# A change to a kernel

A Trainium2 kernel in raw Bass for eight cores. Each change is traced through the code before it is run; then its result is given, and at the end why.

## The kernel

This version passes the check below. Parts that the changes do not touch are left out, as marked.

~~~python
from contextlib import ExitStack
import numpy as np
import concourse.bass as bass
from concourse import mybir
F32 = mybir.dt.float32
F32R = mybir.dt.float32r
ALU = mybir.AluOpType
ACT = mybir.ActivationFunctionType
AX_X = mybir.AxisListType.X
NCORES = 8
P = 128
BATCHES, NQ, D = 32, 56, 128
NK, KD = 1500, 96
HEADS = 16
NE, HID = 8, 512
B = BATCHES // NCORES
TILES = 2
TP = B * NQ // TILES
TOK = B * NQ
HD = D // HEADS
QUADS = 4
QH = HEADS // QUADS
# ... lines 23 to 25 left out
KEY_COLS = {"wk": D, "ident": P}
QUERY_COLS = {"wq": D, "bq": 1, "head_mask": HEADS, "quad_mask": QH, "wv": D}
LATER_COLS = {"gate_in": 2, "bo": D, "wo": D, "wg": NE, "bg": NE, "b1": NU, "b2": D, "lower": NE * NE}
def columns(table):
    at, found = 0, {}
    for name, width in table.items():
# ... lines 32 to 37 left out
def gated_xattn_moe(nc, x, ctxT_in, key_in, query_in, later_in, W1, W2, out):
    CR = KD + 1
    SCALE = float(HD) ** -0.5
    LN_EPS, GATE_EPS = 1e-5, 1e-12
    EULER = float(np.e)
    KT = 12
    KP = NK // KT
    GT = 4
    NG = KT // GT
    CK = GT * KP
    HQ = HEADS * NQ
    HALF = HQ // 2
    QN = QH * NQ
    SR = 3 * QR
    KS = SR + 1
    MT = HQ // P
    MN = MT * NG
    MH = -(-HALF // P)
    PAIRS = HEADS // 2
    PQ = 2 * NQ
    VW = 32
# ... lines 59 to 81 stand in the diff
    LOGITS_STEP, GATES_STEP, BIAS_STEP = 3, 18, 20
    HIDDEN_STEPS = (7, 10, 13, 16, 21)
    CTX_STEPS = (6, 9, 12)
    GW = SL * TP
    GATE_STEPS = 16
    assert KT * KP == NK and MT * P == HQ and TILES * TP == TOK and TP == 2 * NQ
    with ExitStack() as stack:
        def sb(name, shape, dt=F32):
            return stack.enter_context(nc.sbuf_tensor(name, shape, dt))
        def psum(name, shape):
# ... lines 92 to 99 stand in the diff
        query_w = sb("query_w", [P, QUERY_W])
        later = sb("later", [P, LATER_W])
        def part_of(packed, table, name):
            return packed[:, table[name][0]:table[name][1]]
        wk_rows, ident = part_of(key_w, KEY_AT, "wk")[0:CR], part_of(key_w, KEY_AT, "ident")
        wq, bq_c, head_mask, quad_mask, wv = (part_of(query_w, QUERY_AT, n) for n in QUERY_COLS)
        wv_rows = wv[0:CR]
        gate_in, bo_b, wo, wg, bg_b, b1_cols, b2_rows, lower = (
            part_of(later, LATER_AT, n) for n in LATER_COLS)
        gate_tanh = sb("gate_tanh", [P, 2])
        bo_gated = sb("bo_gated", [TP, D])
        minus_half = sb("minus_half", [TP, TILES])
        ln_eps_c = sb("ln_eps_c", [TP, TILES])
        euler = sb("euler", [TP, NE])
        zero = sb("zero", [P, 1])
        x_nat = sb("x_nat", [TP, TILES, D])
        xn = sb("xn", [TP, TILES, D])
# ... lines 117 to 126 left out
        q_h = [sb(f"q_h{k}", [P, HEADS, NQ], F32R) for k in range(2)]
        q_quad = [sb(f"q_quad{k}", [P, QUADS, QN], F32R) for k in range(2)]
        ctx_gelu = sb("ctx_gelu", [P, NE * GW])
        ctxT = [ctx_gelu[0:CR, k * NK:(k + 1) * NK].rearrange("c (t p) -> c t p", p=KP) for k in range(2)]
        ctx_h = sb("ctx_h", [CR, 2, CK], F32R)
        ctx_l = sb("ctx_l", [CR, 2, CK], F32R)
        wk_h = sb("wk_h", [CR, D], F32R)
        wk_l = sb("wk_l", [CR, D], F32R)
        key_h = [sb(f"key_h{k}", [P, KT, KP], F32R) for k in range(2)]
        key_l = [sb(f"key_l{k}", [P, KT, KP], F32R) for k in range(2)]
        keys = sb("keys", [P, 2, QUADS, KT, KP], F32R)
        select = key_l[1][:].rearrange("p t k -> p (t k)")[:, 0:5 * QUADS * QR].rearrange(
            "p (g k r) -> p g k r", g=QUADS, k=5)
        part_max = sb("part_max", [P, MT, NG])
        key_full = sb("key_full", [P, NG, CK])
        neg_max = sb("neg_max", [P, MT, P - SR], F32R)
# ... lines 143 to 145 left out
        val = [val_all[0:KP, k] for k in range(2)]
        prob_all = sb("prob_all", [P, SLOTS, HQ])
        prob = [prob_all[0:KP, k] for k in range(SLOTS)]
# ... lines 149 to 151 left out
        heads = sb("heads", [TP, D])
        headsT = sb("headsT", [P, TP])
        x_bo = sb("x_bo", [TP, TILES, D])
        x1 = sb("x1", [TP, TILES, D])
        xn2 = sb("xn2", [TP, D])
# ... lines 157 to 162 left out
        x_out = sb("x_out", [TP, TILES, D])
# ... lines 164 to 177 left out
        ctx_part = [sem(f"ctx_part{g}") for g in range(NG)]
# ... lines 179 to 182 left out
        k_part_copied = [sem(f"k_part{g}_copied") for g in range(NG)]
# ... lines 184 to 209 left out
        q_h_ready = sem("q_h_ready")
# ... lines 211 to 216 left out
        first_h_ready = sem("first_h_ready")
        k_full_ready = sem("k_full_ready")
        k_h_ready = sem("k_h_ready")
        k_l_ready = sem("k_l_ready")
        max_scored = sem("max_scored")
        max_reduced = sem("max_reduced")
# ... lines 223 to 226 left out
        val_copied = sem("val_copied")
        scored = sem("scored")
        exp_done = sem("exp_done")
# ... lines 230 to 236 left out
        projected = sem("projected")
        x_bo_ready = sem("x_bo_ready")
        x1_ready = sem("x1_ready")
        x2_transposed = sem("x2_transposed")
        x2T_ready = sem("x2T_ready")
        logits_done = sem("logits_done")
        gate_step = sem("gate_step")
        gate_exp = sem("gate_exp")
        gates_transposed = sem("gates_transposed")
        gates_copied = sem("gates_copied")
        biases_done = sem("biases_done")
        biases_added = sem("biases_added")
        hidden_done = sem("hidden_done")
        hidden_kept = sem("hidden_kept")
# ... lines 251 to 256 stand in the diff
        steps = {}
# ... lines 258 to 274 stand in the diff
            for g, step in enumerate(VALUE_STEPS.get(b, ())):
                steps[b, step].append(("value", b + 1, g))
        for b, step, name in ((2, ACC_STEP, "acc"), (2, HEADS_STEP, "heads"), (2, PROJECT_STEP, "project"),
                              (2, TOKENS_STEP, "tokens"), (3, LOGITS_STEP, "logits"), (3, GATES_STEP, "gates"),
                              (3, BIAS_STEP, "biases")):
            steps[b, step].append((name,))
        def jobs_after(u):
            return steps[units[u][0], u % STEPS]
        order = [("key", 0, 0), ("key", 0, 1)] + FRONT
        for u in range(len(units)):
# ... lines 285 to 291 stand in the diff
        def rows_of(b):
            return 2 * (b + 1)
        def read_of(job):
            if job[0] == "key":
                return k_full_ready, NG * job[1] + job[2] + 1
            if job[0] == "value":
                return val_copied, NG * job[1] + job[2] + 1
            if job[0] == "row":
                return rows_placed, 2 * job[1] + job[2] + 1
# ... lines 301 to 306 stand in the diff
            if job[0] not in ("max", "select"):
                bank = FRONT_BANKS.get(job, "misc")
                bank_wait[job] = (q_mix_copied, 2) if job == ("key", 1, 1) else bank_read[bank]
                bank_read[bank] = read_of(job)
# ... lines 311 to 331 stand in the diff
            def load_ctx(b):
                if b >= 2:
                    sp.wait_ge(k_projected, NG * (b - 1))
                    sp.wait_ge(val_done, NG * (b - 1))
                sp.dma_start(ctxT[b % 2][0:KD], ctxT_in[b][0:KD].rearrange("c (t p) -> c t p", p=KP)
                             ).then_inc(ctx_loaded[b % 2], 16)
            def load_ctx_ones(k):
                sp.dma_start(ctxT[k][KD:CR], ctxT_in[k][KD:CR].rearrange("c (t p) -> c t p", p=KP)
                             ).then_inc(ctx_ones_loaded, 16)
            def copy_key_rows(b, g, tiles, copied):
                for n, part in enumerate((key_h[b % 2], key_l[b % 2], key_h[b % 2])):
                    sp.dma_start(keys[n * QR:(n + 1) * QR, b % 2, g, tiles].bitcast(F32),
                                 part[g * QR:(g + 1) * QR, tiles].bitcast(F32)).then_inc(copied, 16)
            def copy_keys(b):
                sp.wait_ge(k_l_ready, NG * (b + 1))
# ... lines 347 to 354 left out
            for g in range(NG):
                sp.dma_start(ctxT[0][0:KD, GT * g:GT * g + GT],
                             ctxT_in[0][0:KD, g * CK:(g + 1) * CK].rearrange("c (t p) -> c t p", p=KP)
# ... lines 358 to 364 left out
            for k, first in ((0, 2), (1, 0), (1, 2)):
                sp.dma_start(keys[SR:KS, k, first:first + 2].bitcast(F32), keys[SR:KS, 0, 0:2].bitcast(F32)
                             ).then_inc(ones_copied, 16)
            for g in range(NG):
# ... lines 369 to 383 left out
                sp.wait_ge(summed, NE * (t + 1))
                sp.dma_start(out[:, t], x_out[:, t]).then_inc(out_stored, 16)
            sp.wait_ge(out_stored, 16 * TILES)
        @block.gpsimd
        def _(pool):
            def root(n, tiles):
                pool.wait_ge(ln_var[n], tiles.stop)
                nc.gpsimd.tensor_tensor(out=var_eps[n][:, tiles], in0=mean_var[n][:, tiles, 1], in1=ln_eps_c[:, tiles],
                                        op=ALU.add).then_inc(ln_eps[n], 1)
                pool.wait_ge(ln_eps[n], tiles.stop if n else 1)
                nc.gpsimd.tensor_tensor(out=rstd[n][:, tiles], in0=var_eps[n][:, tiles], in1=minus_half[:, tiles],
                                        op=ALU.pow).then_inc(ln_rstd[n], 1)
            def spread_heads(b, n):
# ... lines 397 to 403 stand in the diff
                    in1=head_mask[:, heads8].rearrange("p (h a) -> p h a", a=1).to_broadcast([P, HEADS // 2, NQ]),
                    op=ALU.mult).then_inc(q_h_ready, 1)
            def spread_quads(b):
                tokens = slice(b * NQ, (b + 1) * NQ)
                if b >= 2:
                    pool.wait_ge(scored, units_of(b - 2))
                else:
                    pool.wait_ge(q_mix_copied, QUADS // 2)
                for g in range(QUADS):
                    last = nc.gpsimd.tensor_tensor(
                        out=q_quad[b % 2][0:3 * QR, g].rearrange("p (h q) -> p h q", q=NQ),
                        in0=q_mix[:, g:g + 1, tokens].to_broadcast([3 * QR, QH, NQ]),
                        in1=quad_mask[0:3 * QR].rearrange("p (h a) -> p h a", a=1).to_broadcast([3 * QR, QH, NQ]),
                        op=ALU.mult)
                last.then_inc(q_quad_ready, 1)
            def gate_exponentials(t):
                pool.wait_ge(gate_step, GATE_STEPS * t + 3)
                nc.gpsimd.tensor_tensor(out=lexp[:], in0=euler[:], in1=logit[:], op=ALU.pow).then_inc(gate_exp, 1)
            def value_ones(k):
                nc.gpsimd.memset(val[k][:, :, :, HD * 2:VC], 1.0).then_inc(val_ones_ready, 1)
            def split_high(b, g):
                i = NG * b + g
                pool.wait_ge(k_full_ready, i + 1)
                if b >= 2 and g == 0:
                    for n in range(b == 2, 2):
# ... lines 429 to 435 stand in the diff
            def split_low(b, g):
                i = NG * b + g
                tiles = slice(GT * g, GT * g + GT)
                if b == 0:
                    pool.wait_ge(first_h_ready, g + 1)
                    pool.wait_ge(k_full_ready, i + 1)
                else:
                    pool.wait_ge(k_h_ready, i - NG + 1)
                nc.gpsimd.tensor_tensor(out=key_l[b % 2][:, tiles].rearrange("c t p -> c (t p)"),
                                        in0=key_full[:, i % NG],
                                        in1=key_h[b % 2][:, tiles].rearrange("c t p -> c (t p)").bitcast(F32),
                                        op=ALU.subtract).then_inc(k_l_ready, 1)
            def ctx_low(b, g):
                i = NG * (b - 2) + g
                pool.wait_ge(ctx_h_ready, i + 1)
                if i >= 2:
                    pool.wait_ge(k_projected, 2 * NG + i - 1)
# ... lines 453 to 472 left out
            for g in range(1, NG):
# ... lines 474 to 476 left out
            for g in range(NG):
                split_high(1, g)
                split_low(1, g)
            nc.gpsimd.tensor_tensor(out=wk_h[:], in0=wk_rows, in1=zero[0:CR].to_broadcast([CR, D]), op=ALU.add
# ... lines 481 to 491 left out
            for g in range(1, NG):
# ... lines 493 to 502 left out
            for g in range(1, NG):
# ... lines 504 to 508 left out
            nc.gpsimd.tensor_tensor(out=x_bo[:], in0=x_nat[:],
                                    in1=bo_gated[:].rearrange("p (a d) -> p a d", a=1).to_broadcast([TP, TILES, D]),
# ... lines 511 to 516 left out
        def _(act):
            act.dma_start(key_w[:], key_in).then_inc(key_w_loaded, 16)
            act.dma_start(query_w[:], query_in).then_inc(query_w_loaded, 16)
            def key_job(b, g):
                i = NG * b + g
                bank = bank_of(("key", b, g))
                act.wait_ge(k_projected, i + 1)
                if b == 0:
                    nc.scalar.activation(key_h[0][:, GT * g:GT * g + GT],
                                         bank[:, 0:CK].rearrange("c (t p) -> c t p", p=KP),
                                         ACT.Copy).then_inc(first_h_ready, 1)
                else:
                    act.wait_ge(k_l_ready, i - NG + 1)
                nc.scalar.activation(key_full[:, i % NG], bank[:, 0:CK], ACT.Copy).then_inc(k_full_ready, 1)
            def row_job(b, n):
                first, end = ((0, MH), (MH, MT))[n]
# ... lines 533 to 535 left out
                nc.scalar.activation(q_quad[b % 2][SR:KS].rearrange("p g n -> p (g n)")[:, first * P:end * P],
                                     misc_ps[0:KS - SR, 0:(end - first) * P], ACT.Copy).then_inc(rows_placed, 1)
            def round_ctx(b, g):
                i = NG * (b - 2) + g
                act.wait_ge(ctx_loaded[b % 2], 16 * ((b + 1) // 2))
                if i >= 2:
                    act.wait_ge(k_projected, 2 * NG + i - 1)
                nc.scalar.activation(ctx_h[:, i % 2], ctxT[b % 2][:, GT * g:GT * g + GT].rearrange("c t p -> c (t p)"),
                                     ACT.Copy).then_inc(ctx_h_ready, 1)
            def value_job(b, g):
                act.wait_ge(val_done, NG * b + g + 1)
                nc.scalar.activation(val[b % 2][:, GT * g:GT * g + GT, :, 0:2 * HD],
                                     bank_of(("value", b, g))[0:KP].rearrange("k (t p d) -> k t p d", t=GT, d=2 * HD),
                                     ACT.Copy).then_inc(val_copied, 1)
# ... lines 550 to 557 left out
            def do(job):
                if job[0] == "key":
                    key_job(*job[1:])
                elif job[0] == "value":
                    value_job(*job[1:])
                elif job[0] == "row" and job[1] >= 1:
# ... lines 564 to 573 left out
            act.wait_ge(q_copied, 1)
            nc.scalar.activation(q_round[:], q_full[:], ACT.Copy).then_inc(q_rounded, 1)
            for job in FRONT:
                if job == ("select",):
                    act.wait_ge(q_selected, 1)
                    for a in range(QUADS // 2):
                        nc.scalar.activation(q_mix[:, 2 * a:2 * a + 2],
                                             scores_ps[0:SR, a, 0:2 * TOK].rearrange("p (g q) -> p g q", g=2),
                                             ACT.Copy).then_inc(q_mix_copied, 1)
                do(job)
            act.wait_ge(later_loaded, 16)
            nc.scalar.activation(gate_tanh[:], gate_in, ACT.Tanh).then_inc(tanh_ready, 1)
            for u, (b, t, n) in enumerate(units):
                step = u % STEPS
# ... lines 588 to 600 stand in the diff
                act.wait_ge(hidden_kept, 2 * n + 2)
                nc.scalar.activation(gelu[0][:, 2 * n:2 * n + 2], gelu[0][:, 2 * n:2 * n + 2], ACT.Gelu
                                     ).then_inc(gelu_done, 1)
            def gelu_second(e):
                if e % 2:
                    act.wait_ge(hidden_kept, NE + e // 2 + 1)
                    nc.scalar.activation(gelu[1][:, e], gelu[1][:, e], ACT.Gelu).then_inc(gelu_done, 1)
                else:
                    act.wait_ge(hidden_done, NE + e + 1)
                    for sl in range(SL):
                        units = slice(sl * TP, (sl + 1) * TP)
                        ins = nc.scalar.activation(gelu[1][:, e, units], hidden_bank(1, e)[:, units],
                                                   ACT.Gelu, bias=b1_cols[:, SL * e + sl:SL * e + sl + 1])
                    ins.then_inc(gelu_done, 1)
            for n in range(NE // 2):
                gelu_pair(n)
            for e in range(NE):
                gelu_second(e)
        @block.vector
        def _(dve):
            def norm_stats(n, t, src):
                nc.vector.bn_stats(stats[n][:, t], src).then_inc(ln_stats[n], 1)
                dve.wait_ge(ln_stats[n], t + 1)
                nc.vector.bn_aggr(mean_var[n][:, t], stats[n][:, t]).then_inc(ln_var[n], 1)
            def norm_apply(n, t, dst, src):
                dve.wait_ge(ln_rstd[n], t + 1 if n else 1)
# ... lines 627 to 643 stand in the diff
                    dve.wait_ge(neg_zeros_ready, 1)
                nc.vector.tensor_reduce(neg_max[:, first:end, 0], part_max[:, first:end], AX_X, ALU.max, negate=True
                                        ).then_inc(neg_max_ready, 1)
            def place_row(n):
                first, end = ((0, MH), (MH, MT))[n]
                dve.wait_ge(max_transposed, n + 1)
                nc.vector.tensor_copy(q_quad[0][SR:KS].rearrange("p g n -> p (g n)")[:, first * P:end * P],
                                      misc_ps[0:KS - SR, 0:(end - first) * P]).then_inc(rows_placed, 1)
            def do(job):
                if job[0] == "max":
                    max_job(*job[1:])
                elif job[0] == "row" and job[1] == 0:
                    place_row(job[2])
            def finish_acc():
                dve.wait_ge(pv_done, len(units))
                half = slice((B - 1) % 2 * NQ, ((B - 1) % 2 + 1) * NQ)
# ... lines 660 to 679 left out
            def residual(t):
                dve.wait_ge(projected, t + 1)
                dve.wait_ge(x_bo_ready, 1)
                nc.vector.scalar_tensor_tensor(out=x1[:, t], in0=misc_ps[0:TP, 0:D], scalar=gate_tanh[0:TP, 0:1],
# ... lines 684 to 689 left out
            def gate(t, i):
# ... lines 691 to 699 left out
                elif i == 1:
                    ins = nc.vector.reduce_max(lmax[:], logit[:], AX_X)
                elif i == 2:
                    ins = nc.vector.tensor_scalar(logit[:], logit[:], lmax[:], None, ALU.subtract)
                elif i == 3:
                    dve.wait_ge(gate_exp, t + 1)
                    ins = nc.vector.reduce_sum(lsum[:], lexp[:], AX_X)
                elif i == 4:
                    ins = nc.vector.reciprocal(lmax[:], lsum[:])
                elif i == 5:
                    ins = nc.vector.tensor_scalar(gates, lexp[:], lmax[:], None, ALU.mult)
                elif i in (6, 7):
# ... lines 712 to 715 left out
                elif i == 8:
                    ins = nc.vector.tensor_tensor(cmp_eq[:], cmp_eq[:],
                                                  lower[0:TP].rearrange("p (e f) -> p e f", f=NE), ALU.mult)
                elif i == 9:
                    ins = nc.vector.tensor_tensor(cmp_gt[:], cmp_gt[:], cmp_eq[:], ALU.add)
                elif i == 10:
                    ins = nc.vector.reduce_sum(rank[:], cmp_gt[:], AX_X)
                elif i == 11:
                    ins = nc.vector.scalar_tensor_tensor(out=gates, in0=rank[:], scalar=TOP - 0.5, in1=gates,
                                                         op0=ALU.is_lt, op1=ALU.mult)
                elif i == 12:
                    ins = nc.vector.reduce_sum(lsum[:], gates, AX_X)
                elif i == 13:
                    ins = nc.vector.tensor_scalar(lsum[:], lsum[:], GATE_EPS, None, ALU.max)
                elif i == 14:
# ... lines 731 to 737 left out
            def add_biases(t):
                dve.wait_ge(biases_done, t + 1)
                nc.vector.tensor_tensor(x_out[:, t], misc_ps[0:TP, 0:D], x1[:, t], ALU.add).then_inc(biases_added, 1)
# ... lines 741 to 750 left out
            def keep_hidden(t, e):
                dve.wait_ge(hidden_done, NE * t + e + 1)
                bank = hidden_bank(t, e)
                nc.vector.tensor_tensor(gelu[t][:, e].rearrange("p (s q) -> p s q", s=SL),
                                        bank[:, 0:GW].rearrange("p (s q) -> p s q", s=SL),
                                        b1_cols[:, SL * e:SL * e + SL].rearrange("p (s a) -> p s a", a=1)
                                        .to_broadcast([P, SL, TP]), ALU.add).then_inc(hidden_kept, 1)
            def first_key_ones(g):
                nc.vector.memset(keys[SR:KS, 0, g].bitcast(F32), 1.0).then_inc(first_ones_ready, 1)
# ... lines 760 to 765 left out
            for t in range(TILES):
                norm_apply(0, t, xn[:, t], x_nat[:, t])
            dve.wait_ge(key_w_loaded, 16)
            nc.vector.tensor_copy(ident_r[:], ident).then_inc(ident_ready, 1)
            dve.wait_ge(q_projected, 1)
            nc.vector.tensor_scalar(q_full[:], scores_ps[:, 0, 0:TOK], bq_c, None, ALU.add).then_inc(q_copied, 1)
            dve.wait_ge(q_copied, 1)
            heads8 = slice(0, HEADS // 2)
            nc.vector.tensor_tensor(
                q_h[0][:, heads8, :],
                q_full[:, 0:NQ].rearrange("p (a q) -> p a q", a=1).to_broadcast([P, HEADS // 2, NQ]),
                head_mask[:, heads8].rearrange("p (h a) -> p h a", a=1).to_broadcast([P, HEADS // 2, NQ]),
                ALU.mult).then_inc(first_heads_ready, 1)
            for job in FRONT:
# ... lines 780 to 786 stand in the diff
                for job in jobs_after(u):
                    do(job)
                if b == 2:
                    if step == ACC_STEP:
                        denominators(0)
                        normalise(0)
                    if step == HEADS_STEP:
                        copy_headsT(0)
                    if step == PROJECT_STEP:
                        residual(0)
                    if step == PROJECT_STEP + 3:
                        norm_apply(1, 0, xn2[:], x1[:, 0])
                    if step == TOKENS_STEP:
                        copy_tokens(0)
                if b == 3:
                    if step > LOGITS_STEP and step % 2 == 0:
                        i = 3 * (step - LOGITS_STEP - 1) // 2
                        for i in range(i, min(GATE_STEPS, i + 3)):
                            gate(0, i)
                    if step == GATES_STEP:
                        copy_gates(0)
                    if step == BIAS_STEP:
                        add_biases(0)
                    if step in HIDDEN_STEPS:
                        keep_hidden(0, HIDDEN_STEPS.index(step))
# ... lines 812 to 841 left out
        def _(pe):
            mm = nc.tensor.matmul
# ... lines 844 to 847 left out
            def key_job(b, g):
                bank = claim(("key", b, g))
                if b == 0:
                    pe.wait_ge(ctx_part[g], 16)
                    if g == 0:
                        pe.wait_ge(ctx_ones_loaded, 32)
                elif b == 1 and g == 0:
                    pe.wait_ge(ctx_loaded[1], 16)
                if b < 2:
                    mm(bank[:, 0:CK], wk_rows, ctxT[b % 2][:, GT * g:GT * g + GT], start=True, stop=True
                       ).then_inc(k_projected, 1)
                else:
                    i = NG * (b - 2) + g
                    pe.wait_ge(wk_l_ready, 1)
                    pe.wait_ge(ctx_h_ready, i + 1)
                    mm(bank[:, 0:CK], wk_h[:], ctx_h[:, i % 2], start=True, stop=False)
                    mm(bank[:, 0:CK], wk_l[:], ctx_h[:, i % 2], start=False, stop=False)
# ... lines 865 to 888 stand in the diff
                bank = claim(("row", b, n))
                pe.wait_ge(neg_max_ready, 2 * b + n + 1)
                if b == n == 0:
                    pe.wait_ge(ident_ready, 1)
                first, end = ((0, MH), (MH, MT))[n]
                for m in range(first, end):
                    last = mm(bank[0:P - SR, (m - first) * P:(m - first + 1) * P], neg_max[:, m], ident_r[:],
                              start=True, stop=True)
                last.then_inc(max_transposed, 1)
            def value_job(b, g):
                bank = claim(("value", b, g))
                if (b, g) == (0, 0):
                    pe.wait_ge(query_w_loaded, 16)
                if b >= 2 and g == 0:
                    pe.wait_ge(ctx_loaded[b % 2], 16 * ((b + 1) // 2))
                for t in range(GT):
                    last = mm(bank[0:KP, t * D:(t + 1) * D], ctxT[b % 2][:, GT * g + t], wv_rows,
                              start=True, stop=True)
                last.then_inc(val_done, 1)
            def select_quads():
                pe.wait_ge(select_ready, 1)
                pe.wait_ge(q_split, 1)
                pe.wait_ge(*read_of(("key", 0, 1)))
                for g in range(QUADS):
                    place = scores_ps[0:SR, g // 2, (g % 2) * TOK:(g % 2 + 1) * TOK]
                    mm(place, select[:, g, 0:3].rearrange("p k r -> p (k r)"), q_round[:],
                       start=True, stop=False)
                    last = mm(place, select[:, g, 2:5].rearrange("p k r -> p (k r)"), q_low[:],
                              start=False, stop=True)
                last.then_inc(q_selected, 1)
            def score_unit(u):
                b, t, n = units[u]
                if b == 0 and n == 0 and t % GT == 0:
                    pe.wait_ge(k_part_copied[t // GT], 16 * 3 * QUADS // 2)
                if t == 0:
                    if b or n:
                        pe.wait_ge(*keys_copied(b, n))
                    if n == 0:
                        pe.wait_ge(q_quad_ready, b + 1)
                    if u == 0:
                        pe.wait_ge(first_ones_ready, 2)
                        pe.wait_ge(*read_of(("key", 1, 1)))
# ... lines 931 to 947 stand in the diff
                for j in range(J):
                    last = mm(pv_ps[VW * j:VW * j + VC, r * PQ:(r + 1) * PQ], val[b % 2][:, t, J * r + j, :],
                              prob_of(u)[:, j * PQ:(j + 1) * PQ], start=(t == 0 and r == 0), stop=(t == KT - 1),
                              skip_group_check=True)
                last.then_inc(pv_done, 1)
            def transpose_acc(t):
                pe.wait_ge(acc_copied, 2 * t + 2)
                if t == 0:
                    claim(("acc",))
                else:
                    pe.wait_ge(biases_added, 1)
                for n in range(2 * R):
                    last = nc.tensor.transpose(misc_ps[0:TP, n * P:(n + 1) * P], acc[:, n // 2, n % 2], ident)
                last.then_inc(acc_transposed, 1)
# ... lines 962 to 966 left out
            def project(t):
# ... lines 968 to 970 left out
                mm(misc_ps[0:TP, 0:D], headsT[:], wo, start=True, stop=True).then_inc(projected, 1)
# ... lines 972 to 976 left out
            def make_logits(t):
# ... lines 978 to 980 left out
                mm(misc_ps[0:TP, 0:NE], x2T[:, t * TP:(t + 1) * TP], wg, start=True, stop=True).then_inc(logits_done, 1)
            def transpose_gates(t):
                pe.wait_ge(gate_step, GATE_STEPS * (t + 1))
                if t == 0:
                    claim(("gates",))
                nc.tensor.transpose(misc_ps[0:NE, 0:TP], gates_all[:, t], ident[0:TP, 0:TP]
                                    ).then_inc(gates_transposed, 1)
            def weigh_biases(t):
                pe.wait_ge(gates_copied, t + 1)
                if t == 0:
                    claim(("biases",))
                mm(misc_ps[0:TP, 0:D], gatesT[:, t * TP:(t + 1) * TP], b2_rows[0:NE], start=True, stop=True
                   ).then_inc(biases_done, 1)
            def hidden(t, e):
# ... lines 995 to 1004 stand in the diff
                    elif e >= 4:
                        pe.wait_ge(gelu_done, NE // 2 + e - 3)
                    elif e >= 2:
                        pe.wait_ge(summed, e + 1)
                bank = hidden_bank(t, e)
                for sl in range(SL):
                    last = mm(bank[:, sl * TP:(sl + 1) * TP], w1[:, e, sl * P:(sl + 1) * P],
                              x2T[:, t * TP:(t + 1) * TP], start=True, stop=True)
                last.then_inc(hidden_done, 1)
            def second(k):
                t, e = k // NE, k % NE
# ... lines 1016 to 1024 stand in the diff
                              w2[:, e, sl * D:(sl + 1) * D], start=(sl == 0), stop=(sl == SL - 1))
                last.then_inc(multiplied, 1)
            pe.wait_ge(warm_ready, 1)
            for i in range(3):
                mm(misc_ps[:, 0:448], warm[:, 0:P], warm[:, 0:448], start=True, stop=True)
            pe.wait_ge(key_w_loaded, 16)
            key_job(0, 0)
            pe.wait_ge(ln_done[0], 2)
            for t in range(TILES):
                last = nc.tensor.transpose(misc_ps[:, t * TP:(t + 1) * TP], xn[:, t], ident[0:TP, 0:TP])
            last.then_inc(xn_transposed, 1)
            key_job(0, 1)
            pe.wait_ge(xnT_copied, 1)
            pe.wait_ge(query_w_loaded, 16)
            mm(scores_ps[:, 0, 0:TOK], wq, xnT[:], start=True, stop=True).then_inc(q_projected, 1)
            def do(job):
                if job[0] == "key":
                    key_job(*job[1:])
                elif job[0] == "value":
                    value_job(*job[1:])
                elif job[0] == "max":
                    max_job(*job[1:])
                elif job[0] == "row":
                    row_job(*job[1:])
                elif job[0] == "select":
                    select_quads()
                elif job[0] == "acc":
                    transpose_acc(0)
                elif job[0] == "heads":
                    transpose_heads(0)
                elif job[0] == "project":
                    project(0)
                elif job[0] == "tokens":
                    transpose_tokens(0)
                elif job[0] == "logits":
                    make_logits(0)
                elif job[0] == "gates":
                    transpose_gates(0)
                elif job[0] == "biases":
                    weigh_biases(0)
            for job in FRONT:
                do(job)
            for u, (b, t, n) in enumerate(units):
                score_unit(u)
                for v in weighed_after(u):
                    value_unit(v)
                for job in jobs_after(u):
                    do(job)
# ... lines 1073 to 1079 stand in the diff
            hidden(0, NE - 1)
            transpose_heads(1)
            second(0)
            project(1)
            second(1)
            second(2)
            second(3)
            transpose_tokens(1)
            second(4)
            make_logits(1)
            for e in range(NE):
                hidden(1, e)
                if e + 5 < NE:
                    second(e + 5)
# ... lines 1094 to 1098 left out
def _packed(table, width, parts):
    a = np.zeros((P, width), np.float32)
    for name, v in parts.items():
        a[0:v.shape[0], table[name][0]:table[name][1]] = v
    return a
def kernel(x, ctx_768, g_xattn, g_ffn, L0_xattn_Wq, L0_xattn_bq, L0_xattn_Wk, L0_xattn_bk, L0_xattn_Wv, L0_xattn_bv,
# ... lines 1105 to 1110 left out
    part = np.arange(P)
# ... lines 1112 to 1114 left out
    query_in = _packed(QUERY_AT, QUERY_W, {
        "head_mask": (part[:, None] // HD == np.arange(HEADS)[None]).astype(np.float32),
        "quad_mask": (part[:, None] // HD % QH == np.arange(QH)[None]).astype(np.float32),
# ... lines 1118 to 1125 left out
    W2 = np.ascontiguousarray(np.asarray(L0_ffn_W2).reshape(NE, SL, P, D).transpose(2, 0, 1, 3).reshape(P, NE, HID))
    xs = np.asarray(x).reshape(NCORES, TILES, TP, D).transpose(0, 2, 1, 3)
    ctxs = np.asarray(ctx_768).reshape(NCORES, B, NK, KD).transpose(0, 1, 3, 2)
    ctxs = np.concatenate([ctxs, np.ones((NCORES, B, 1, NK), np.float32)], axis=2)
    in_maps = [{"x": np.ascontiguousarray(xs[c]), "ctxT": np.ascontiguousarray(ctxs[c]), "key": key_in,
                "query": query_in, "later": later, "W1": W1, "W2": W2} for c in range(NCORES)]
    nc = bacc.Bacc("TRN2", target_bir_lowering=False, num_devices=1)
    args = [nc.dram_tensor(f"{n}_dram", a.shape, F32, kind="ExternalInput").ap() for n, a in in_maps[0].items()]
    out = nc.dram_tensor("out_dram", (TP, TILES, D), F32, kind="ExternalOutput").ap()
    gated_xattn_moe(nc, *args, out)
    r = run_bass_kernel_spmd(nc, [{f"{n}_dram": a for n, a in m.items()} for m in in_maps],
                             core_ids=list(range(NCORES)))
    return np.concatenate([r.results[c]["out_dram"].transpose(1, 0, 2).reshape(B, NQ, D) for c in range(NCORES)],
                          axis=0)
~~~

## The check

Each version is built for the chip and then run in the instruction-level simulator with its race detector on. The run must end, and the outputs must be finite and agree with the reference within bounds. A version can fail by a data race, a semaphore race, a deadlock, NaN or inf, wrong values, a read of memory that it has not written, or a refusal by the build. The simulator fills memory that was never written with NaN and refuses most reads of bytes that still belong to an earlier tile.

## Change 1, to the kernel above

~~~diff
--- before.py
+++ after.py
@@ -59,23 +59,26 @@
     VC = 2 * HD + 1
     J, R = 4, 2
     TOP = 2
-    SLOTS = 5
+    SLOTS = 7
     STEPS = 2 * KT
     GROUP = 6
     LAG = 2 * SLOTS
-    PAIRS_OF_MAX = [(m, m + 2, g, g + 1) for g in range(NG) for m in range(0, MH, 2)]
-    FIRST_PAIRS = len(PAIRS_OF_MAX)
-    PAIRS_OF_MAX += [(MH, MH + 2, g, g + 1) for g in range(NG)] + [(MT - 1, MT, 0, 2), (MT - 1, MT, 2, NG)]
-    NP = len(PAIRS_OF_MAX)
+    LATE = 1
+    SB = 4
+    SECOND_MAX = [(m, m + 1, g) for g in range(NG) for m in range(MH, MT)]
+    MAX_JOBS = [[(m, m + 2, g) for g in range(NG) for m in range(0, MH, 2)] + SECOND_MAX]
+    MAX_JOBS += [[(m, m + 1, g) for g in range(NG) for m in range(MH)] + SECOND_MAX] * (B - 1)
+    FIRST_PAIRS = len(MAX_JOBS[0]) - len(SECOND_MAX)
     FRONT = [("key", 0, 2), ("max", 0, 0), ("select",), ("max", 0, 1), ("value", 0, 0), ("max", 0, 2),
              ("value", 0, 1), ("max", 0, 3), ("value", 0, 2), ("key", 1, 0), ("max", 0, 4),
              ("key", 1, 1), ("max", 0, 5), ("key", 1, 2), ("row", 0, 0)]
     FRONT_BANKS = {("key", 0, 0): "pv", ("key", 0, 1): "second", ("key", 0, 2): "pv", ("value", 0, 1): "pv",
                    ("key", 1, 0): "first", ("key", 1, 1): "second", ("key", 1, 2): "pv"}
-    OWN_STEPS = (0, 1, 3, 4, 5)
-    NEXT_STEPS = (9, 11, 13, 15, 17, 19, 21, 23)
-    LATE_STEPS = (1, 3, 5)
-    ROW_STEPS = (22, 8)
+    OWN_STEPS = {0: (0, 1, 1, 2, 3, 3, 4, 5, 5), 1: (0, 1, 2, 3, 4), 2: (0, 1, 2, 3), 3: (0, 1, 2, 3)}
+    NEXT_STEPS = {0: (8, 9, 10, 11, 12, 13, 14, 15, 16, 17, 18, 19, 20, 21, 22, 23),
+                  1: (7, 8, 9, 10, 11, 12, 13, 14, 15, 16, 17, 18, 19, 20, 21, 22, 23),
+                  2: (7, 8, 9, 10, 11, 12, 13, 14, 15, 16, 17, 18, 19, 20, 21, 22, 23)}
+    ROW_STEPS = {0: (21, 8), 1: (21, 6), 2: (21, 6), 3: (21, 6)}
     KEY_STEPS = (10, 14, 16)
     VALUE_STEPS = {0: (2, 4, 7), 1: (2, 4, 20), 2: (10, 16, 20)}
     ACC_STEP, HEADS_STEP, PROJECT_STEP, TOKENS_STEP = 3, 6, 8, 14
@@ -92,8 +95,8 @@
             return stack.enter_context(nc.psum_tensor(name, shape, F32))
         def sem(name):
             return stack.enter_context(nc.semaphore(name))
-        scores_ps = psum("scores_ps", [P, 2, 512])
-        prep_ps = psum("prep_ps", [P, 4, 512])
+        scores_ps = psum("scores_ps", [P, SB, 512])
+        max_ps = psum("max_ps", [P, 2, 512])
         pv_ps = psum("pv_ps", [P, 512])
         misc_ps = psum("misc_ps", [P, 512])
         key_w = sb("key_w", [P, KEY_W])
@@ -251,6 +254,8 @@
         gelu_done = sem("gelu_done")
         multiplied = sem("multiplied")
         summed = sem("summed")
+        def max_size(b, i):
+            return MAX_JOBS[b][i][1] - MAX_JOBS[b][i][0]
         units = [(b, t, n) for b in range(B) for n in range(2) for t in range(KT)]
         def units_of(b):
             return STEPS * (b + 1)
@@ -258,17 +263,14 @@
         for b in range(B):
             for step in range(STEPS):
                 steps[b, step] = []
-        for i, step in enumerate(OWN_STEPS):
-            steps[0, step].append(("max", 0, FIRST_PAIRS + i))
         for b in range(B):
+            for i, step in enumerate(OWN_STEPS[b]):
+                steps[b, step].append(("max", b, len(MAX_JOBS[b]) - len(OWN_STEPS[b]) + i))
+            for i, step in enumerate(NEXT_STEPS.get(b, ())):
+                steps[b, step].append(("max", b + 1, i))
+            steps[b, ROW_STEPS[b][1]].append(("row", b, 1))
             if b + 1 < B:
-                for i, step in enumerate(NEXT_STEPS):
-                    steps[b, step].append(("max", b + 1, i))
-                steps[b, ROW_STEPS[0]].append(("row", b + 1, 0))
-            if b >= 1:
-                for i, step in enumerate(LATE_STEPS):
-                    steps[b, step].append(("max", b, len(NEXT_STEPS) + i))
-            steps[b, ROW_STEPS[1]].append(("row", b, 1))
+                steps[b, ROW_STEPS[b][0]].append(("row", b + 1, 0))
             if b + 2 < B:
                 for g, step in enumerate(KEY_STEPS):
                     steps[b, step].append(("key", b + 2, g))
@@ -285,7 +287,7 @@
             order += jobs_after(u)
         max_order = [job[1:] for job in order if job[0] == "max"]
         row_order = [job[1:] for job in order if job[0] == "row"]
-        assert max_order == [(b, i) for b in range(B) for i in range(NP)]
+        assert max_order == [(b, i) for b in range(B) for i in range(len(MAX_JOBS[b]))]
         assert row_order == [(b, n) for b in range(B) for n in range(2)]
         for kind in ("key", "value"):
             assert [job[1:] for job in order if job[0] == kind] == [(b, g) for b in range(B) for g in range(NG)]
@@ -301,6 +303,21 @@
             return {"acc": (heads_ready, 1), "heads": (headsT_copied, 1), "project": (x1_ready, 1),
                     "tokens": (x2T_ready, 1), "logits": (gate_step, 1), "gates": (gates_copied, 1),
                     "biases": (biases_added, 1)}[job[0]]
+        def maxes_before(b):
+            return sum(len(jobs) for jobs in MAX_JOBS[:b])
+        max_at = {job: k for k, job in enumerate(max_order)}
+        max_slot, max_free = {}, {}
+        reader, singles = {}, 0
+        for job, k in max_at.items():
+            if max_size(*job) == 2:
+                max_slot[job] = 2 * (k % 2)
+            else:
+                max_slot[job] = singles % 2
+                singles += 1
+            used = range(max_slot[job], max_slot[job] + max_size(*job))
+            max_free[job] = max(reader.get(slot, 0) for slot in used)
+            for slot in used:
+                reader[slot] = k + 1
         bank_wait = {}
         bank_read = {"misc": (xnT_copied, 1), "pv": None, "first": (q_mix_copied, 1), "second": None}
         for job in order:
@@ -311,21 +328,21 @@
         def bank_of(job):
             return {"misc": misc_ps, "pv": pv_ps, "first": scores_ps[:, 0], "second": scores_ps[:, 1]}[FRONT_BANKS.get(job, "misc")]
         def max_banks(b, i):
-            m0, m1, g0, g1 = PAIRS_OF_MAX[i]
-            first = 2 * ((NP * b + i) % 2)
-            return prep_ps[:, first:first + (m1 - m0) * (g1 - g0)]
+            slot = max_slot[b, i]
+            if slot >= 2:
+                return scores_ps[:, slot:slot + 2, 0:CK]
+            return max_ps[:, slot:slot + max_size(b, i), 0:CK]
         def keys_copied(b, n):
             return k_copied[b % 2][n], 16 * 3 * (QUADS // 2) * (b // 2 + (n == 1 or b % 2 == 1))
         def prob_of(u):
             return prob[u // 2 % SLOTS][:, u % 2 * HALF:(u % 2 + 1) * HALF]
         def weighed_after(u):
-            return range(u - GROUP, u) if u and u % GROUP == 0 else ()
+            end = u - LATE
+            return range(end - GROUP, end) if end > 0 and end % GROUP == 0 else ()
         def second_bank(k):
-            return prep_ps[0:TP, k if k < 4 else k % 2, 0:D]
+            return scores_ps[0:TP, k, 0:D] if 2 <= k < 4 else max_ps[0:TP, k % 2, 0:D]
         def hidden_bank(t, e):
-            if t == 0 or e % 4 >= 2:
-                return prep_ps[:, e % 4]
-            return scores_ps[:, e % 4]
+            return max_ps[:, e % 2] if t == 0 else scores_ps[:, e % 4]
         block = stack.enter_context(nc.Block())
         @block.sync
         def _(sp):
@@ -397,7 +414,7 @@
                 tokens = slice(b * NQ, (b + 1) * NQ)
                 heads8 = slice(n * HEADS // 2, (n + 1) * HEADS // 2)
                 if b >= 2:
-                    pool.wait_ge(max_reduced, NP * (b - 1))
+                    pool.wait_ge(max_reduced, maxes_before(b - 1))
                 nc.gpsimd.tensor_tensor(
                     out=q_h[b % 2][:, heads8, :],
                     in0=q_full[:, tokens].rearrange("p (a q) -> p a q", a=1).to_broadcast([P, HEADS // 2, NQ]),
@@ -429,7 +446,7 @@
                         pool.wait_ge(*keys_copied(b - 2, n))
                     for part_copied in k_part_copied:
                         pool.wait_ge(part_copied, 16 * 3 * QUADS // 2)
-                    pool.wait_ge(max_reduced, NP * (b - 1))
+                    pool.wait_ge(max_reduced, maxes_before(b - 1))
                 nc.gpsimd.tensor_tensor(out=key_h[b % 2][:, GT * g:GT * g + GT].rearrange("c t p -> c (t p)"),
                                         in0=key_full[:, i % NG], in1=zero[:].to_broadcast([P, CK]), op=ALU.add
                                         ).then_inc(k_h_ready, 1)
@@ -588,13 +605,13 @@
                 act.wait_ge(scored, u + 1)
                 if u >= LAG:
                     act.wait_ge(pv_done, u - LAG + 1)
-                nc.scalar.activation(prob_of(u), scores_ps[0:KP, u % 2, 0:HALF], ACT.Exp, scale=SCALE
+                nc.scalar.activation(prob_of(u), scores_ps[0:KP, u % SB, 0:HALF], ACT.Exp, scale=SCALE
                                      ).then_inc(exp_done, 1)
                 if b + 2 < B and step in CTX_STEPS:
                     round_ctx(b + 2, CTX_STEPS.index(step))
                 for job in jobs_after(u):
                     do(job)
-                if step == 0 and b > 0:
+                if step == LATE and b > 0:
                     finish_acc(b - 1)
             nc.scalar.activation(table_warm[:], gate_tanh[:, 0:1], ACT.Gelu)
             def gelu_pair(n):
@@ -627,17 +644,17 @@
                 nc.vector.tensor_scalar(dst, src, mean_var[n][:, t, 0:1], rstd[n][:, t:t + 1],
                                         ALU.subtract, ALU.mult).then_inc(ln_done[n], 1)
             def max_job(b, i):
-                m0, m1, g0, g1 = PAIRS_OF_MAX[i]
-                if b >= 1 and i in (0, FIRST_PAIRS):
+                m0, m1, g = MAX_JOBS[b][i]
+                first = len(MAX_JOBS[b]) - len(SECOND_MAX)
+                if b >= 1 and i in (0, first):
                     dve.wait_ge(neg_max_ready, 2 * b - (i == 0))
-                dve.wait_ge(max_scored, NP * b + i + 1)
-                part = part_max[:, m0:m1, g0] if m1 - m0 == 2 else part_max[:, m0, g0:g1]
-                nc.vector.reduce_max(part, max_banks(b, i)[:, :, 0:CK], AX_X).then_inc(max_reduced, 1)
-                if i in (FIRST_PAIRS - 1, NP - 1):
-                    negate_max(b, i == NP - 1)
+                dve.wait_ge(max_scored, max_at[b, i] + 1)
+                nc.vector.reduce_max(part_max[:, m0:m1, g], max_banks(b, i), AX_X).then_inc(max_reduced, 1)
+                if i in (first - 1, len(MAX_JOBS[b]) - 1):
+                    negate_max(b, int(i >= first))
             def negate_max(b, n):
                 first, end = ((0, MH), (MH, MT))[n]
-                dve.wait_ge(max_reduced, NP * b + (FIRST_PAIRS, NP)[n])
+                dve.wait_ge(max_reduced, maxes_before(b + 1) - (1 - n) * len(SECOND_MAX))
                 if b >= 1:
                     dve.wait_ge(max_transposed, 2 * b + n - 1)
                 else:
@@ -780,7 +797,7 @@
                 do(job)
             for u, (b, t, n) in enumerate(units):
                 step = u % STEPS
-                if u == ROW_STEPS[1]:
+                if u == ROW_STEPS[0][1]:
                     dve.wait_ge(tanh_ready, 1)
                     nc.vector.tensor_scalar(bo_gated[:], bo_b[0:TP], gate_tanh[0:TP, 0:1], None, ALU.mult
                                             ).then_inc(bo_ready, 1)
@@ -865,24 +882,24 @@
                     pe.wait_ge(ctx_l_ready, i + 1)
                     mm(bank[:, 0:CK], wk_h[:], ctx_l[:, i % 2], start=False, stop=True).then_inc(k_projected, 1)
             def max_job(b, i):
-                m0, m1, g0, g1 = PAIRS_OF_MAX[i]
+                m0, m1, g = MAX_JOBS[b][i]
                 if i == 0:
                     if b == 0:
                         pe.wait_ge(first_heads_ready, 1)
                     else:
                         pe.wait_ge(q_h_ready, 2 * b)
-                if m1 == MH and g0 == 0:
+                if m1 >= MH and g == 0:
                     pe.wait_ge(q_h_ready, 2 * b + 1)
-                if i < FIRST_PAIRS and m0 == 0:
+                if m0 == 0:
                     if b == 0:
-                        pe.wait_ge(first_h_ready, g0 + 1)
+                        pe.wait_ge(first_h_ready, g + 1)
                     else:
-                        pe.wait_ge(k_h_ready, NG * (b - 1) + g0 + 1)
-                if NP * b + i >= 2:
-                    pe.wait_ge(max_reduced, NP * b + i - 1)
+                        pe.wait_ge(k_h_ready, NG * (b - 1) + g + 1)
+                if max_free[b, i]:
+                    pe.wait_ge(max_reduced, max_free[b, i])
                 banks = max_banks(b, i)
-                for k, (m, g) in enumerate((m, g) for m in range(m0, m1) for g in range(g0, g1)):
-                    last = mm(banks[:, k, 0:CK], q_h[b % 2][:].rearrange("p h q -> p (h q)")[:, m * P:(m + 1) * P],
+                for m in range(m0, m1):
+                    last = mm(banks[:, m - m0], q_h[b % 2][:].rearrange("p h q -> p (h q)")[:, m * P:(m + 1) * P],
                               key_h[b % 2][:, GT * g:GT * g + GT], start=True, stop=True)
                 last.then_inc(max_scored, 1)
             def row_job(b, n):
@@ -931,17 +948,19 @@
                     else:
                         pe.wait_ge(ones_copied, 16 * 3)
                     pe.wait_ge(rows_placed, 2 * b + n + 1)
-                if u >= 2:
-                    pe.wait_ge(exp_done, u - 1)
+                if u >= SB:
+                    pe.wait_ge(exp_done, u - SB + 1)
                 for g in (2 * n, 2 * n + 1):
-                    last = mm(scores_ps[0:KP, u % 2, (g % 2) * QN:(g % 2 + 1) * QN], keys[0:KS, b % 2, g, t],
+                    last = mm(scores_ps[0:KP, u % SB, (g % 2) * QN:(g % 2 + 1) * QN], keys[0:KS, b % 2, g, t],
                               q_quad[b % 2][0:KS, g], start=True, stop=True)
                 last.then_inc(scored, 1)
             def value_unit(u):
                 b, t, r = units[u]
                 pe.wait_ge(exp_done, u + 1)
                 if t == 0 and r == 0:
-                    pe.wait_ge(val_copied, NG * (b + 1) + 2 * (b == 0))
+                    pe.wait_ge(val_copied, NG * (b + 1))
+                    if b == 0:
+                        pe.wait_ge(*read_of(("key", 1, 2)))
                     pe.wait_ge(val_ones_ready, min(b + 1, 2))
                     if b >= 1:
                         pe.wait_ge(acc_copied, b)
@@ -995,10 +1014,10 @@
                 if t == 0:
                     if e == 0:
                         pe.wait_ge(w1_loaded, 16 * 4)
-                    if e < 4:
-                        pe.wait_ge(max_reduced, NP * B)
+                    if e < 2:
+                        pe.wait_ge(max_reduced, maxes_before(B))
                     else:
-                        pe.wait_ge(hidden_kept, e - 3)
+                        pe.wait_ge(hidden_kept, e - 1)
                 else:
                     if e >= 4 and e % 2:
                         pe.wait_ge(hidden_kept, NE + (e - 4) // 2 + 1)
@@ -1016,9 +1035,9 @@
                 pe.wait_ge(gelu_done, e // 2 + 1 if t == 0 else NE // 2 + e + 1)
                 if k == 0:
                     pe.wait_ge(w2_loaded, 16 * 4)
-                if k < 4:
-                    pe.wait_ge(hidden_kept, NE - 3 + k)
-                else:
+                if k < 2:
+                    pe.wait_ge(hidden_kept, NE - 1 + k)
+                elif k >= 4:
                     pe.wait_ge(summed, k - 3 if k < 6 else k - 1)
                 for sl in range(SL):
                     last = mm(second_bank(k), gelu[t][:, e, sl * TP:(sl + 1) * TP],
@@ -1073,7 +1092,7 @@
                 if b == 3 and u % STEPS in HIDDEN_STEPS:
                     hidden(0, HIDDEN_STEPS.index(u % STEPS))
             hidden(0, NE - 3)
-            for v in range(len(units) - GROUP, len(units)):
+            for v in range((len(units) - 1 - LATE) // GROUP * GROUP, len(units)):
                 value_unit(v)
             hidden(0, NE - 2)
             transpose_acc(1)
~~~

### Trace

**Step 1. Hunks in order.**
- Constants: `SLOTS` 5→7, `LATE = 1`, `SB = 4`. `MAX_JOBS` replaces `PAIRS_OF_MAX`, and the step tables become dicts.
- PSUM: `scores_ps` 2→4 banks, and `prep_ps` (4) becomes `max_ps` (2).
- `max_size`, the filling of `steps`, and the order assert.
- `maxes_before`, `max_at`, `max_slot`, `max_free`.
- `max_banks`, `weighed_after`, `second_bank`, `hidden_bank`.
- Pool: two `max_reduced` thresholds.
- Act: `u % SB`, and `finish_acc` at `LATE`.
- DVE: `max_job`, `negate_max`, and the `bo_gated` index.
- PE: `max_job`, the score bank wait, `value_unit` waits, `hidden` and `second` waits, and the final value range.

**Step 2. PSUM and SBUF space.** PSUM holds 4+2+1+1 = 8 banks, exactly the eight that exist. `prob_all` grows by 2·896·4 = 7168 bytes per partition. Several allocations are left out, so the total cannot be formed. Adding the printed tensors with guessed widths for the rest lands near 208 KiB, so this stays a residual risk.

**Step 3. Job counts.** `HALF` = 448, `MH` = 4, `MT` = 7, `NG` = 3. `MAX_JOBS[0]` has 6 doubles and 9 singles, 15 in all; the others have 12+9 = 21. FRONT issues 6 and `OWN_STEPS[0]` has 9 entries, giving 15. `NEXT_STEPS[0]` has 16 and `OWN_STEPS[1]` has 5, giving 21. The next two batches have 17+4 = 21. Own steps end by 5 and next steps begin at 7, so the order assert holds. Rows run (b,1) at 8 or 6, then (b+1,0) at 21, so that assert holds too.

**Step 4. Max slots.** For k=0..5 the slots are 0,2,0,2,0,2, and slot 2 is `scores_ps[:, 2:4, 0:CK]`. Job 2 waits `max_reduced` 1 and job 3 waits 2. k=6 is the first single: slot 0, whose last reader is k=4, so the wait is 5. k=7: slot 1, wait 5. k=8: slot 0, wait 7. Later singles alternate over `max_ps` only. The last has k=77 and waits for the job two earlier. `reduce_max` takes [P,n,500] into `part_max[:, m0:m1, g]`, [P,n], with one PSUM input. Each 500-column matmul stays in one bank.

**Step 5. Do scores at u=2,3 overwrite banks still being reduced?** u=2 has no `exp_done` wait. At u=0, however, PE passes `pe.wait_ge(rows_placed, 2 * b + n + 1)`, value 1. That copy follows the row matmuls, which wait `neg_max_ready` 1. The negate waits `max_reduced` at 15−9 = 6, covering job 5. Banks 0 and 1 are released by `read_of(("key", 1, 1))`, `k_full_ready` 5. No collision. From u=4 the wait is `exp_done` 1, the reader of the same bank; at u=95 it is 92, the reader of u=91.

**Step 6. Max inputs.** Column tile m=3 (384..511) straddles heads 8 and up. `m1 >= MH and g == 0` catches m1=4 in both lists and waits `q_h_ready` 2b+1. `m0 == 0` waits for each g of `key_h`, before any second-half job. Pool overwrites buffers of b−2 after `maxes_before(b - 1)`: 15 for b=2 and 36 for b=3, which are all jobs of batches 0 and 0..1.

**Step 7. `part_max` and `neg_max` reuse.** Job (1,0) waits `neg_max_ready` 1 and (1,12) waits 2. The negates wait 6 and 15 for b=0, then 27 and 36 for b=1. `max_transposed` 2b+n−1 is the row of the previous batch and same half. For b=0, job (1,11) is at step 19 and row (1,0) at 21. For b=1, job (2,11) is at step 18. Rows are issued after the maxima they need.

**Step 8. Value lag.** `weighed_after(7)` gives 0..5, 13 gives 6..11, and 91 gives 84..89. The tail starts at (96−2)//6·6 = 90, so every unit occurs once. Exp 14 reuses slot 0 and waits `pv_done` 1, issued at u=7. Exp 18 waits 5, available from u=7; exp 19 waits 6. Before issuing values 12..17 at u=19, PE has needed only exp 16 for its score, then exp 18. There is no cycle.

`finish_acc(1)` on Act at u=49 waits for values 42..47, which PE issues at u=49. `acc` is transposed at u=51. Values 48.. start at u=55 after `acc_copied` 2. That order closes.

**Step 9. pv bank at the first value.** Its front users are key (0,0), key (0,2), value (0,1) and key (1,2). `val_copied` 3 covers the value, and `read_of(("key", 1, 2))` is `k_full_ready` 6, covering the last key. The old threshold 5 needed value jobs of batch 1; the new one needs only front work.

**Step 10. Misc bank with earlier rows.** In batch 2 at step 6 the list holds row (2,1), then heads. The row claims after `heads_ready` 1, which DVE makes after the step 3 jobs. Heads claims after `rows_placed` 6, copied by Act. In batch 3 the logits at step 3 are read by gate 0 at step 4, and row (3,1) at step 6 waits for it. PE, Act and DVE take jobs in the same `order`, so the claim chain agrees. DVE's `u == ROW_STEPS[0][1]` is still 8.

**Step 11. Hidden, tile 0.** e=0,1 wait `max_reduced` 78, whose last job is at step 3 of batch 3. e=2 waits `hidden_kept` 1 and e=4 waits 3. e=7 waits 6, the release of e=5. Each threshold matches bank e%2.

Could stricter waits close a loop? `hidden(0, 7)` now needs keeps through e=5 before `transpose_heads(1)`. `second(0)` needs keeps through e=6 before `project(1)`. If DVE kept e=6 only after `residual(1)`, this would hang. The order of those DVE calls is in lines 812 to 841, left out, so no fault is shown.

**Step 12. Second products and tile 1.** `second(0)` writes `max_ps` bank 0 after 7 keeps and `second(1)` bank 1 after 8. k=2,3 write `scores_ps` 2,3, last read by exps 94 and 95; PE has passed `exp_done` 96 in `value_unit(95)`. k=4 waits `summed` 1, k=5 waits 2, k=6 waits 5, k=8 waits 7: the previous user of each bank. `hidden(1, 0)` and `(1, 1)` use score banks drained by exps 92 and 93. e=2,3 wait `summed` 3 and 4. From e=4 the reader of e−4 is awaited through `gelu_done` or `hidden_kept`.

**Step 13. Weighing.** No printed line gives a fault. The riskiest new access is the score at u=2 into a bank the maxima used, closed by the `rows_placed` wait at u=0. What remains is the unseen DVE tail order (a hang) and the SBUF total (a refusal). The forecast is a pass.

Verdict before the run: it passes the check (chance of passing: 77 in 100).

### Result

The version passed the check. It also gave the right result on a Trainium2 chip.

## Why change 1 passed

A near version failed with a data race:

~~~text
RaceCondition: Single-core race (core 0)
READ(q_h0) without proper synchronization with prior op WRITE(q_h0) which is Pool instruction #18, but this READ is only synchronized with Pool instructions through #17.
Prior Instruction I-175 :  PL TensorTensor out=[dt.float32r@q_h0_set+448:[[896, 128], [1, 448]]] in=[dt.float32@q_full_set:[[224, 128], [0, 8], [1, 56]], dt.float32@query_w_set+137:[[277, 128], [1, 8], [0, 56]]] op=AluOpType.mult  update:S[q_h_ready]++1
[cut]
~~~

From that version to this one:

~~~diff
--- before.py
+++ after.py
@@ -64,5 +64,5 @@
     GROUP = 6
     LAG = 2 * SLOTS
-    LATE = 2
+    LATE = 1
     SB = 4
     SECOND_MAX = [(m, m + 1, g) for g in range(NG) for m in range(MH, MT)]
@@ -889,5 +889,5 @@
                     else:
                         pe.wait_ge(q_h_ready, 2 * b)
-                if m1 > MH and g == 0:
+                if m1 >= MH and g == 0:
                     pe.wait_ge(q_h_ready, 2 * b + 1)
                 if m0 == 0:
~~~

The tightest place is the first half's last column tile. `q_h` flattened has 56 columns per head, so heads 8 to 15 begin at column 448. Job (2, 4, 0) of batch 0 reads columns 256 to 511, and tile m=3 alone reads 384 to 511. It crosses into the half that Pool writes with `q_h_ready`. The DVE's `first_heads_ready` covers only heads 0 to 7.

`if m1 >= MH and g == 0:` makes PE wait for `q_h_ready` at 2b+1, which is 1 for batch 0. It also catches (3, 4, 0) in the lists of single tiles. With `m1 > MH`, the first job to wait would be (4, 5, 0), too late.

The message shows this: the Pool write starts at `q_h0_set+448`, reads `q_full` from offset 0, so it belongs to batch 0, and updates `q_h_ready`. The unsynchronised READ is likely the matmul of tile m=3 in (2, 4, 0), since the message does not name the reader. The kernel before the change had `m1 == MH and g0 == 0`, which covered the same tile.

The deciding rule comes from the message and the code: a PE read of Pool's output needs a wait that covers Pool's write, here the wait on Pool's `q_h_ready`. The overview page agrees, since engines synchronise only through semaphores.

The trace in hindsight. The forecast was right. Step 6 decided the case that the near version breaks: it saw that m=3 straddles the halves and quoted the guard. Step 13 ranked the score at u=2 as riskiest instead; its `rows_placed` closure holds.

Step 8 is false in "needed only exp 16 for its score, then exp 18". Numbered from 0 as in that step, score 19 waits for `exp_done` 16, so exp 15, and value 17 waits for 18, so exp 17. The conclusion of no cycle stands.

Step 2 rested on guessed widths and step 11 left the DVE tail order open on left-out lines. The pass settles both: the build found room, and no hang occurred, on the chip as well.

To carry over. When a change regroups jobs over a buffer written in halves by two engines, compute each job's column range against the write boundary and check that the first job to cross it waits for the second writer.
